# Placement of the tanh and gate steps of the feed-forward half inside the unit loop, on the scalar and vector engines

A Trainium2 kernel in raw Bass, reviewed for correctness before it was run.

## The reference

~~~python
import numpy as np
import jax
import jax.numpy as jnp
def _softmax(x, axis=-1):
    return jax.nn.softmax(x, axis=axis)
def _gelu(x):
    return jax.nn.gelu(x, approximate=True)
def _silu(x):
    return jax.nn.silu(x)
def _sigmoid(x):
    return jax.nn.sigmoid(x)
def _layernorm(x, axis=-1, eps=1e-05):
    m = jnp.mean(x, axis=axis, keepdims=True)
    v = jnp.var(x, axis=axis, keepdims=True)
    return (x - m) / jnp.sqrt(v + eps)
def _scatter_add(tgt, idx, src, axis=0):
    return tgt.at[idx].add(src)
def _segment_sum(src, seg, n):
    return jax.ops.segment_sum(src, seg, n)
kernel_name = 'mk_xattn_ffn_d1_seqx_r4_f5fc03'
def setup_inputs(seed: int=0):
    np.random.seed(seed)
    _w = jnp.asarray
    def _rec_inputs():
        import jax
        import jax.numpy as jnp
        _rk = jax.random.key(seed)
        x = -0.0002928 + 1 * jax.random.normal(jax.random.fold_in(_rk, 1), (8, 256, 512), jnp.float32)
        _lenS = 256 - jax.random.randint(jax.random.fold_in(_rk, 7), (8,), 0, max(1, 256 // 4) + 1, jnp.int32)
        _lenS2 = 256 - jax.random.randint(jax.random.fold_in(_rk, 8), (8,), 0, max(1, 256 // 4) + 1, jnp.int32)
        _ctx_2048P = jax.random.normal(jax.random.fold_in(_rk, 11), (8, 16, 512), jnp.float32)
        _ctx_2048c = jax.random.dirichlet(jax.random.fold_in(_rk, 511), 0.3 * jnp.ones((16,), jnp.float32), (8, 256))
        _ctx_2048t = jnp.einsum('bsk,bkd->bsd', _ctx_2048c, _ctx_2048P)
        _ctx_2048t = _ctx_2048t * jax.lax.rsqrt(jnp.mean(jnp.square(_ctx_2048t)) + 1e-12) * 0.953939
        ctx_2048 = -1.39393e-06 + 0.999914 * (_ctx_2048t + 0.3 * jax.random.normal(jax.random.fold_in(_rk, 611), (8, 256, 512), jnp.float32))
        return (x, ctx_2048)
    x, ctx_2048 = _rec_inputs()
    def _L0_xattn_setup():
        import jax, jax.numpy as jnp
        import numpy as np
        B, S, E, NH = (2, 256, 512, 16)
        DH = E // NH
        EPS = 1e-06
        def _mlstm_forward(q, k, v, Wi, bi, Wf, bf, ln_scale):
            b, s, e = q.shape
            nh = Wi.shape[1]
            dh = e // nh
            x = jnp.concatenate([q, k, v], axis=-1)
            ig = (x @ Wi + bi).transpose(0, 2, 1)[..., None]
            fg = (x @ Wf + bf).transpose(0, 2, 1)[..., None]
            split = lambda t: t.reshape(b, s, nh, dh).transpose(0, 2, 1, 3)
            qh, kh, vh = (split(q), split(k), split(v))
            log_f = jax.nn.log_sigmoid(fg)
            log_f_cum = jnp.concatenate([jnp.zeros((b, nh, 1, 1), q.dtype), jnp.cumsum(log_f, axis=2)], axis=2)
            fg_mat = log_f_cum - jnp.transpose(log_f_cum, (0, 1, 3, 2))
            ltr = jnp.tril(jnp.ones((s, s), dtype=bool))
            log_fg = jnp.where(ltr, fg_mat[:, :, 1:, 1:], -jnp.inf)
            log_D = log_fg + jnp.transpose(ig, (0, 1, 3, 2))
            max_log_D = jnp.max(log_D, axis=-1, keepdims=True)
            D = jnp.exp(log_D - max_log_D)
            qk = jnp.einsum('bhsd,bhtd->bhst', qh, kh) / jnp.sqrt(jnp.asarray(dh, q.dtype))
            C = qk * D
            normalizer = jnp.maximum(jnp.abs(C.sum(-1, keepdims=True)), jnp.exp(-max_log_D))
            Cn = C / (normalizer + EPS)
            h = jnp.einsum('bhst,bhtd->bhsd', Cn, vh)
            mu = h.mean(-1, keepdims=True)
            var = ((h - mu) ** 2).mean(-1, keepdims=True)
            hn = (h - mu) * jax.lax.rsqrt(var + EPS)
            hn = hn * ln_scale.reshape(1, nh, 1, dh)
            return hn.transpose(0, 2, 1, 3).reshape(b, s, e)
        key = jax.random.key(seed)
        ks = jax.random.split(key, 6)
        q = jax.random.normal(ks[0], (B, S, E), dtype=jnp.float32)
        k = jax.random.normal(ks[1], (B, S, E), dtype=jnp.float32)
        v = jax.random.normal(ks[2], (B, S, E), dtype=jnp.float32)
        Wi = jax.random.normal(ks[3], (3 * E, NH), dtype=jnp.float32) * 0.02
        bi = jax.random.normal(ks[4], (NH,), dtype=jnp.float32) * 0.1
        Wf = jax.random.normal(ks[5], (3 * E, NH), dtype=jnp.float32) * 0.02
        bf = jnp.linspace(3.0, 6.0, NH, dtype=jnp.float32)
        ln_scale = jnp.ones((E,), dtype=jnp.float32)
        return {'q': q, 'k': k, 'v': v, 'Wi': Wi, 'bi': bi, 'Wf': Wf, 'bf': bf, 'ln_scale': ln_scale}
    _L0_xattn_all = _L0_xattn_setup()
    _L0_xattn_in = {k: v for k, v in _L0_xattn_all.items() if k in ('Wi', 'bi', 'Wf', 'bf', 'ln_scale')}
    del _L0_xattn_all
    def _L0_ffn_setup():
        import jax, jax.numpy as jnp
        import numpy as np
        _FP4_LUT = jnp.array([0.0, 0.5, 1.0, 1.5, 2.0, 3.0, 4.0, 6.0, -0.0, -0.5, -1.0, -1.5, -2.0, -3.0, -4.0, -6.0], dtype=jnp.float32)
        GROUP_SIZE = 128
        EPS = 1e-06
        def _dequant_fp4(packed_i32, scales_f16, group_size):
            out_f, in_p = packed_i32.shape
            w = packed_i32.astype(jnp.uint32)
            shifts = jnp.arange(8, dtype=jnp.uint32) * 4
            nib = w[:, :, None] >> shifts & jnp.uint32(15)
            vals = _FP4_LUT[nib.astype(jnp.int32)].reshape(out_f, in_p * 8)
            s = scales_f16.astype(jnp.float32).T
            s_full = jnp.repeat(s, group_size, axis=1)
            return vals * s_full
        key = jax.random.key(seed)
        k1, k2, k3, k4, k5 = jax.random.split(key, 5)
        B, S, H, I = (4, 512, 512, 1408)
        x = jax.random.normal(k1, (B, S, H), dtype=jnp.float32)
        gate_up_packed = jax.random.randint(k2, (2 * I, H // 8), 0, 2147483647, dtype=jnp.int32)
        gate_up_scales = jax.random.uniform(k3, (H // GROUP_SIZE, 2 * I), dtype=jnp.float32).astype(jnp.float16)
        down_packed = jax.random.randint(k4, (H, I // 8), 0, 2147483647, dtype=jnp.int32)
        down_scales = jax.random.uniform(k5, (I // GROUP_SIZE, H), dtype=jnp.float32).astype(jnp.float16)
        return {'x': x, 'gate_up_packed': gate_up_packed, 'gate_up_scales': gate_up_scales, 'down_packed': down_packed, 'down_scales': down_scales}
    _L0_ffn_all = _L0_ffn_setup()
    _L0_ffn_in = {k: v for k, v in _L0_ffn_all.items() if k in ('gate_up_packed', 'gate_up_scales', 'down_packed', 'down_scales')}
    del _L0_ffn_all
    return {'x': x, 'ctx_2048': ctx_2048, 'L0_xattn_Wi': _L0_xattn_in['Wi'], 'L0_xattn_bi': _L0_xattn_in['bi'], 'L0_xattn_Wf': _L0_xattn_in['Wf'], 'L0_xattn_bf': _L0_xattn_in['bf'], 'L0_xattn_ln_scale': _L0_xattn_in['ln_scale'], 'L0_ffn_gate_up_packed': _L0_ffn_in['gate_up_packed'], 'L0_ffn_gate_up_scales': _L0_ffn_in['gate_up_scales'], 'L0_ffn_down_packed': _L0_ffn_in['down_packed'], 'L0_ffn_down_scales': _L0_ffn_in['down_scales']}
def reference(x, ctx_2048, L0_xattn_Wi, L0_xattn_bi, L0_xattn_Wf, L0_xattn_bf, L0_xattn_ln_scale, L0_ffn_gate_up_packed, L0_ffn_gate_up_scales, L0_ffn_down_packed, L0_ffn_down_scales):
    import jax
    import jax.numpy as jnp
    def _L0_xattn_ref(q, k, v, Wi, bi, Wf, bf, ln_scale):
        import jax, jax.numpy as jnp
        import numpy as np
        B, S, E, NH = (2, 256, 512, 16)
        DH = E // NH
        EPS = 1e-06
        def _mlstm_forward(q, k, v, Wi, bi, Wf, bf, ln_scale):
            b, s, e = q.shape
            nh = Wi.shape[1]
            dh = e // nh
            x = jnp.concatenate([q, k, v], axis=-1)
            ig = (x @ Wi + bi).transpose(0, 2, 1)[..., None]
            fg = (x @ Wf + bf).transpose(0, 2, 1)[..., None]
            split = lambda t: t.reshape(b, s, nh, dh).transpose(0, 2, 1, 3)
            qh, kh, vh = (split(q), split(k), split(v))
            log_f = jax.nn.log_sigmoid(fg)
            log_f_cum = jnp.concatenate([jnp.zeros((b, nh, 1, 1), q.dtype), jnp.cumsum(log_f, axis=2)], axis=2)
            fg_mat = log_f_cum - jnp.transpose(log_f_cum, (0, 1, 3, 2))
            ltr = jnp.tril(jnp.ones((s, s), dtype=bool))
            log_fg = jnp.where(ltr, fg_mat[:, :, 1:, 1:], -jnp.inf)
            log_D = log_fg + jnp.transpose(ig, (0, 1, 3, 2))
            max_log_D = jnp.max(log_D, axis=-1, keepdims=True)
            D = jnp.exp(log_D - max_log_D)
            qk = jnp.einsum('bhsd,bhtd->bhst', qh, kh) / jnp.sqrt(jnp.asarray(dh, q.dtype))
            C = qk * D
            normalizer = jnp.maximum(jnp.abs(C.sum(-1, keepdims=True)), jnp.exp(-max_log_D))
            Cn = C / (normalizer + EPS)
            h = jnp.einsum('bhst,bhtd->bhsd', Cn, vh)
            mu = h.mean(-1, keepdims=True)
            var = ((h - mu) ** 2).mean(-1, keepdims=True)
            hn = (h - mu) * jax.lax.rsqrt(var + EPS)
            hn = hn * ln_scale.reshape(1, nh, 1, dh)
            return hn.transpose(0, 2, 1, 3).reshape(b, s, e)
        return _mlstm_forward(q, k, v, Wi, bi, Wf, bf, ln_scale)
    def _L0_ffn_ref(x, gate_up_packed, gate_up_scales, down_packed, down_scales):
        import jax, jax.numpy as jnp
        import numpy as np
        _FP4_LUT = jnp.array([0.0, 0.5, 1.0, 1.5, 2.0, 3.0, 4.0, 6.0, -0.0, -0.5, -1.0, -1.5, -2.0, -3.0, -4.0, -6.0], dtype=jnp.float32)
        GROUP_SIZE = 128
        EPS = 1e-06
        def _dequant_fp4(packed_i32, scales_f16, group_size):
            out_f, in_p = packed_i32.shape
            w = packed_i32.astype(jnp.uint32)
            shifts = jnp.arange(8, dtype=jnp.uint32) * 4
            nib = w[:, :, None] >> shifts & jnp.uint32(15)
            vals = _FP4_LUT[nib.astype(jnp.int32)].reshape(out_f, in_p * 8)
            s = scales_f16.astype(jnp.float32).T
            s_full = jnp.repeat(s, group_size, axis=1)
            return vals * s_full
        I = gate_up_packed.shape[0] // 2
        w_gu = _dequant_fp4(gate_up_packed, gate_up_scales, GROUP_SIZE)
        w_down = _dequant_fp4(down_packed, down_scales, GROUP_SIZE)
        gate_up = jnp.einsum('bsh,oh->bso', x, w_gu)
        gate, up = (gate_up[..., :I], gate_up[..., I:])
        h = jax.nn.silu(gate) * up
        y = jnp.einsum('bsi,hi->bsh', h, w_down)
        rms = jnp.sqrt(jnp.mean(y * y, axis=-1, keepdims=True) + EPS)
        return y / rms
    x = x + _L0_xattn_ref(_layernorm(x, axis=-1), ctx_2048, ctx_2048, L0_xattn_Wi, L0_xattn_bi, L0_xattn_Wf, L0_xattn_bf, L0_xattn_ln_scale)
    x = x + _L0_ffn_ref(_layernorm(x, axis=-1), L0_ffn_gate_up_packed, L0_ffn_gate_up_scales, L0_ffn_down_packed, L0_ffn_down_scales)
    return x
_drawn_inputs = setup_inputs
def setup_inputs(seed=0):
    import zlib
    import numpy as np
    out = dict(_drawn_inputs(seed))
    spreads = {'L0_xattn_ln_scale': (1.0, 0.2)}
    factors = {'L0_xattn_bi': 64.0}
    for name, (base, spread) in spreads.items():
        noise = np.random.default_rng([zlib.crc32(name.encode()), seed]).standard_normal(out[name].shape)
        drawn = base * np.exp(spread * noise) if base else spread * noise
        out[name] = jnp.asarray(drawn.astype(out[name].dtype))
    for name, factor in factors.items():
        out[name] = (out[name] * factor).astype(out[name].dtype)
    return out
~~~

## The kernel before

This version passed the check below.

Parts that the change does not touch are left out, as marked.

~~~python
from contextlib import ExitStack
import concourse.bass as bass
from concourse import mybir
F32 = mybir.dt.float32
F16 = mybir.dt.float16
I32 = mybir.dt.int32
ALU = mybir.AluOpType
ACT = mybir.ActivationFunctionType
AX = mybir.AxisListType
P = 128
B, S, E, NH = 8, 256, 512, 16
DH = E // NH
PAIRS = B // 2
TT = 2 * S // P
KT = E // P
HG = P // DH
I = 1408
FT = I // P
GU = 2 * FT
NW = E // 8
DW = I // 8
BLKS = 2
UNITS = 2 * KT
PX = 1024.0
EPS_LN = 1e-5
EPS = 1e-6
FP4_SCALE = 16384.0
SIGN_MASK = 0x80008000 - (1 << 32)
MAGN_MASK = 0x0E000E00
VAR_MAX = 1e38
RSQRT_START = float(0x5F3759DF)
GROWS = DH + NH
GSIDE = 64
TDEEP = 4
SCORES_AT = tuple(2 * u + 1 for u in range(UNITS))
SCORES = {h: u for u, h in enumerate(SCORES_AT)}
EXPS = {h - 2: u for u, h in enumerate(SCORES_AT) if u}
MASKS = {0: 0, **EXPS}
VALUES = {h + 1: u for u, h in enumerate(SCORES_AT)}
READ_O = {h + 2: u for u, h in enumerate(SCORES_AT)}
ADD = {h + 2: u for u, h in enumerate(SCORES_AT)}
SQUARES = {SCORES_AT[-2] + 3: 0, SCORES_AT[-1] + 3: 1}
SPARE = 19
PARTS = ((0, 1), (2,), (3,))
GU_PREP = {0: range(5), 1: range(5, 7), 2: range(7, 9), 3: range(9, FT)}
DN_PREP = {6: range(4), 7: range(4, 8), 8: range(8, FT)}
DN_WORDS_AT = 2
# ... lines 48 to 63 left out
def xattn_ffn(nc, x, ctx, ctxT, Wi, bi, Wf, bf, ln_scale, gu_packed, gu_scales, dn_packed, dn_scales, out):
# ... lines 65 to 68 left out
    negm_dram = nc.dram_tensor("negm_dram", (2 * NH, S), F32, kind="Internal").ap()
    es = ExitStack()
    with es:
        def sb(name, shape, dt=F32):
            return es.enter_context(nc.sbuf_tensor(name, shape, dt))
        def sem(name):
            return es.enter_context(nc.semaphore(name))
# ... lines 76 to 140 left out
        pf = es.enter_context(nc.psum_tensor("pf", [P, 4, 512], F32))
        pq = es.enter_context(nc.psum_tensor("pq", [P, 3, 512], F32))
        po = es.enter_context(nc.psum_tensor("po", [P, 512], F32))
# ... lines 144 to 409 left out
                                   ).then_inc(h_ready, 1)
            def down(q, part):
                pool.wait_ge(ms_ready, 3 * q + part + 1)
                c = slice(PARTS[part][0], PARTS[part][-1] + 1)
                pool.tensor_tensor(yr[:, c], ms[:, c], neghalf[:, c], ALU.pow).then_inc(yr_ready, 1)
            def iteration(p, q, n):
                for h in range(GU):
                    if q is not None:
                        sum_t(q, h)
                        if h % 2 == 1 and h > 1:
                            gated(q, h // 2 - 1)
                    if p is not None and h in MASKS:
                        mask(p, MASKS[h])
                    if q is None and h == 14:
                        rstd1(n)
                if q is None:
                    post(p)
                    norm2(p)
                    centre_v(n)
                    return
                if q is not None:
                    gated(q, FT - 1)
                if n is not None:
                    rstd1(n)
                if p is not None:
                    post(p)
                    norm2(p)
                if n is not None:
                    centre_v(n)
                if q is not None:
                    down(q, 0)
                    down(q, 1)
                    down(q, 2)
            setup()
            rstd1(0)
            centre_v(0)
            iteration(0, None, 1)
            for p in range(1, PAIRS - 1):
                iteration(p, p - 1, p + 1)
            iteration(PAIRS - 1, PAIRS - 2, None)
            iteration(None, PAIRS - 1, None)
        @block.scalar
        def _(act):
            chain = Chain(act, act_g)
            def read_xT(p):
                for m in range(KT):
                    act.wait_ge(xT_done, KT * p + m + 1)
                    if m == 0 and not (isinstance(p, int) and p == 0):
                        act.wait_ge(qk_done, UNITS * p)
                        act.wait_ge(pv_done, UNITS * p)
                    act.activation(xT[:, m], pq[:, m % 2], ACT.Copy).then_inc(xT_read, 1)
            def softplus(p):
                chain.start(p)
                act.wait_ge(absf_ready, p + 1)
                chain.link(act.activation(lf[:, 1], lf[:, 0], ACT.Exp, scale=-1.0))
                act.activation(lf[:, 2], lf[:, 1], ACT.Ln, bias=1.0).then_inc(softp_ready, 1)
            def floors(p):
                act.wait_ge(aT_ready, p + 1)
                if not (isinstance(p, int) and p == 0):
                    act.wait_ge(hvar_ready, p)
                act.activation(floor[:].rearrange("q b c h -> q c b h"),
                               pm[:, 4 * NH:8 * NH].rearrange("q (c b h) -> q c b h", c=2, b=2),
                               ACT.Exp).then_inc(floor_ready, 1)
                act.activation(decay[:].rearrange("q b h -> q (b h)"), pm[:, 8 * NH:10 * NH], ACT.Exp
                               ).then_inc(floor_ready, 1)
            def exps(p, u, half):
                hg, b = u // 2, u % 2
                if half == 0:
                    act.wait_ge(s_negm[u % 4], 32 * p + 16 * (u // 4) + 16)
                    act.wait_ge(aT_ready, p + 1)
                    if u >= 2:
                        act.wait_ge(pv_done, UNITS * p + u - 1)
                    elif not (isinstance(p, int) and p == 0):
                        act.wait_ge(hvar_ready, p)
                for hh in range(HG // 2):
                    h = 2 * half + hh
                    bh = b * NH + hg * HG + h
                    for c in range(BLKS):
                        last = act.activation(dmat[:, u % 2, half, c, hh], negm[:, u % 4, h, c * P:(c + 1) * P],
                                              ACT.Exp, bias=aT[:, c, bh:bh + 1])
                last.then_inc(exp_done, 1)
            def read_o(p, u):
                hg, b = u // 2, u % 2
                act.wait_ge(pv_done, UNITS * p + u + 1)
                act.activation(tok[:, 2 * b:2 * b + 2, hg * HG:(hg + 1) * HG, :].rearrange(
                                   "q c h d -> q c (h d)"),
                               po[:, 0:2 * HG * (DH + 1)].rearrange("q (c n) -> q c n", c=2),
                               ACT.Copy).then_inc(o_read, 1)
            def squares(p, b):
                act.wait_ge(o_whole, UNITS * p + UNITS - 1 + b)
                act.wait_ge(pv_done, UNITS * p + UNITS - 1 + b)
                g = slice(b * 2 * NH, (b + 1) * 2 * NH)
                act.activation(osq[:, g], tok[:].rearrange("q t h d -> q (t h) d")[:, g, 0:DH], ACT.Square
                               ).then_inc(osq_ready, 1)
            def read_yT(p):
                for n in range(KT):
                    act.wait_ge(yT_done, KT * p + n + 1)
                    if n == 0 and not (isinstance(p, int) and p == 0):
                        act.wait_ge(pu_done, 8 * FT * p)
                    act.activation(yT[:, 0, n], bank_y(p, n), ACT.Copy).then_inc(yh_ready, 1)
            def scale_t(q, h):
                o = h // 2 + h % 2 * FT
                if h >= TDEEP:
                    act.wait_ge(tsum_ready, 2 * FT * q + h - TDEEP + 1)
                for g in range(2):
                    act.wait_ge(pu_done, 8 * FT * q + 4 * h + g + 1)
                    act.activation(ts[:, h % TDEEP, g], bank(q, h, g), ACT.Copy,
                                   scale=gu_scale[:, g * GU + o:g * GU + o + 1]).then_inc(t_ready, 1)
            def tanh(q, j):
                act.wait_ge(tsum_ready, 2 * FT * q + 2 * j + 1)
                if j >= 2:
                    act.wait_ge(h_ready, FT * q + j - 1)
                act.activation(th[:, j % 2], ffn[:, 4 + j % 2], ACT.Tanh, scale=0.5).then_inc(th_ready, 1)
            def down(q, tt):
                act.wait_ge(dn_done, TT * q + tt + 1)
                if tt == 0:
                    act.wait_ge(h_ready, FT * q + FT)
                if tt > 0:
                    act.wait_ge(ss_ready, TT * q + tt)
                act.activation(th[:, 0], pf[:, tt], ACT.Square, accum_out=ssq[:, tt:tt + 1]
                               ).then_inc(ss_ready, 1)
            def read_scales():
                act.wait_ge(sc_done, 1)
                act.activation(gu_scale[:].rearrange("q (g w o) -> q g w o", g=KT, w=2)[:, :, 0],
                               pf[:, 0].bitcast(F16)[:, 0:KT * GU].rearrange(
                                   "q (g w o) -> q g w o", g=KT, w=2)[:, :, 0],
                               ACT.Copy, scale=1.0 / PX).then_inc(sc_ready, 1)
                act.activation(gu_scale[:].rearrange("q (g w o) -> q g w o", g=KT, w=2)[:, :, 1],
                               pf[:, 0].bitcast(F16)[:, 0:KT * GU].rearrange(
                                   "q (g w o) -> q g w o", g=KT, w=2)[:, :, 1],
                               ACT.Copy, scale=0.5 / PX).then_inc(sc_ready, 1)
                act.activation(dn_scale[:], pf[:, 1].bitcast(F16)[:, 0:FT * KT], ACT.Copy,
                               scale=FP4_SCALE).then_inc(sc_ready, 1)
            def prepare(j):
                for n in GU_PREP.get(j, ()):
                    act.wait_ge(gut_done, n + 1)
                    act.activation(gu_val[:, 2 * n:2 * n + 2].rearrange("q o g k -> q (o g k)"),
                                   pf[:, n % 4].bitcast(F16), ACT.Copy, scale=FP4_SCALE).then_inc(gut_read, 1)
                for n in DN_PREP.get(j, ()):
                    act.wait_ge(dnt_done, n + 1)
                    act.activation(w_down[:, n], pf[:, n % 4], ACT.Copy).then_inc(dnt_read, 1)
            def iteration(p, q, n):
                for h in range(GU):
                    if q is not None:
                        scale_t(q, h)
                    elif h % 2 == 0 and h > 0:
                        prepare(h // 2)
                    if p is not None and h in READ_O:
                        read_o(p, READ_O[h])
                    if q is not None:
                        if h % 2 == 0 and h > 0:
                            tanh(q, h // 2 - 1)
                    if p is not None:
                        if h in EXPS:
                            exps(p, EXPS[h], 0)
                            if q is None:
                                exps(p, EXPS[h], 1)
                        if q is not None and h - 1 in EXPS:
                            exps(p, EXPS[h - 1], 1)
                        if h in SQUARES:
                            squares(p, SQUARES[h])
                if q is not None:
                    tanh(q, FT - 1)
                if q is not None:
                    down(q, 0)
                if n is not None:
                    read_xT(n)
                    softplus(n)
                if q is not None:
                    down(q, 1)
                    down(q, 2)
                if q is None:
                    read_yT(p)
                if n is not None:
                    floors(n)
                if p is not None and q is not None:
                    read_yT(p)
                if n is not None:
                    exps(n, 0, 0)
                    exps(n, 0, 1)
                if q is not None:
                    down(q, 3)
            read_xT(0)
            read_scales()
            softplus(0)
            prepare(0)
            floors(0)
            exps(0, 0, 0)
            exps(0, 0, 1)
            iteration(0, None, 1)
            for p in range(1, PAIRS - 1):
                iteration(p, p - 1, p + 1)
            iteration(PAIRS - 1, PAIRS - 2, None)
            iteration(None, PAIRS - 1, None)
        @block.tensor
        def _(pe):
            def turn_x(p):
                first = isinstance(p, int) and p <= 1
                pe.wait_ge(xn_ready, p + 1)
                if not (isinstance(p, int) and p == 0):
                    pe.wait_ge(prod_done, 2 * UNITS * p)
                    pe.wait_ge(later_ready, UNITS * p)
                if not first:
                    pe.wait_ge(t_ready, 4 * FT * (p - 1))
                for m in range(KT):
                    if m >= 2:
                        pe.wait_ge(xT_read, KT * p + m - 1)
                    for tt in range(TT):
                        last = pe.transpose(pq[:, m % 2, tt * P:(tt + 1) * P], xg[:, tt, m * P:(m + 1) * P],
                                            ident[:])
                    last.then_inc(xT_done, 1)
            def gate_sums(p):
                pe.wait_ge(xT_read, KT * (p + 1))
                pe.wait_ge(s_ctxT, 16 * KT * (p + 1))
                if isinstance(p, int) and p == 0:
                    pe.wait_ge(wg_ready, 1)
                elif not (isinstance(p, int) and p == 1):
                    pe.wait_ge(acc_ready, 4 * FT * (p - 1))
                for k in range(KT):
                    for side in range(2):
                        r = side * GSIDE
                        last = pe.matmul(pm[r:r + GROWS, :], w_gate[:, side * KT + k], xT[:, side * KT + k],
                                         start=(k == 0), stop=(k == KT - 1))
                last.then_inc(g_done, 1)
            def turn_back(p):
                pe.wait_ge(am_ready, 2 * p + 2)
                take_wait(pe)
                for w in range(2):
                    for c in range(2):
                        for b in range(2):
                            k = (2 * (2 * w + c) + b) * NH
                            last = pe.transpose(pm[:, k:k + NH], am[:, w, b * S + c * P:b * S + (c + 1) * P],
                                                ident[0:NH, 0:NH])
                for b in range(2):
                    last = pe.transpose(pm[:, (8 + b) * NH:(9 + b) * NH], lf[:, 0, b * S + P:(b + 1) * S],
                                        ident[0:NH, 0:NH])
                last.then_inc(back_done, 1)
            def scores(p, q, u, hh):
                hg, b = u // 2, u % 2
                if u == 0 and hh == 0:
                    pe.wait_ge(floor_ready, 2 * p + 2)
                if hh == 0:
                    pe.wait_ge(xT_read, KT * p + hg + 1)
                    if u > 0:
                        pe.wait_ge(prod_done, 2 * UNITS * p + 2 * u)
                    elif q is not None:
                        pe.wait_ge(t_ready, 4 * FT * q + 1)
                        pe.wait_ge(acc_ready, 4 * FT * q + 1)
                else:
                    pe.wait_ge(qk_half, UNITS * p + u + 1)
                for blk in range(BLKS):
                    t0 = b * S + blk * P
                    for half in range(2):
                        r = slice((2 * half + hh) * DH, (2 * half + hh + 1) * DH)
                        c = (blk * 2 + hh) * P
                        last = pe.matmul(pq[:, 2 * half, c:c + P], xT[r, KT + hg, t0:t0 + P],
                                         xT[r, hg, t0:t0 + P], start=True, stop=True)
                last.then_inc(qk_done if hh else qk_half, 1)
            def state_sums(p, q, u):
                hg, b = u // 2, u % 2
                pe.wait_ge(vw_ready, 2 * UNITS * p + 2 * u + 2)
                if u > 0:
                    pe.wait_ge(later_ready, UNITS * p + u)
                elif q is not None:
                    pe.wait_ge(t_ready, 4 * FT * q + 2)
                pe.matmul(pq[:, 1, 0:HG * (DH + 1)], ctx_sb[:, 2 * b, hg * P:(hg + 1) * P],
                          vw[:, u % 2].rearrange("q h d -> q (h d)"), start=True, stop=True
                          ).then_inc(st_done, 1)
            def values(p, q, u):
                hg, b = u // 2, u % 2
                if u == 0 and q is not None:
                    pe.wait_ge(acc_ready, 4 * FT * q + 2)
                if u == 0:
                    pe.wait_ge(v_ready, TT * p + TT)
                if u > 0:
                    pe.wait_ge(o_read, UNITS * p + u)
                elif not (isinstance(p, int) and p == 0):
                    pe.wait_ge(o_read, UNITS * p)
                for half in range(2):
                    pe.wait_ge(prod_done, 2 * UNITS * p + 2 * u + 1 + half)
                    for s in range(BLKS):
                        for hh in range(2):
                            h = 2 * half + hh
                            pe.matmul(po[:, (s * HG + h) * (DH + 1):(s * HG + h + 1) * (DH + 1)],
                                      dmat[:, u % 2, half, s, hh], v_sb[:, 2 * b + s, hg * HG + h],
                                      start=True, stop=True)
                pe.wait_ge(state_ready, UNITS * p + u + 1)
                pe.matmul(pq[:, 1, HG * (DH + 1):2 * HG * (DH + 1)], xT[:, hg, b * S + P:(b + 1) * S],
                          state[:, u % 2].rearrange("q h d -> q (h d)"), start=True, stop=True
                          ).then_inc(pv_done, 1)
            def turn_y(p):
                pe.wait_ge(yn_ready, p + 1)
                if p < PAIRS - 1:
                    pe.wait_ge(xT_read, KT * (p + 2))
                else:
                    pe.wait_ge(prod_done, 2 * UNITS * (p + 1))
                    pe.wait_ge(later_ready, UNITS * (p + 1))
                    pe.wait_ge(t_ready, 4 * FT * p)
                for n in range(KT):
                    if n >= 2:
                        pe.wait_ge(yh_ready, KT * p + n - 1)
# ... lines 711 to 714 left out
                    last.then_inc(yT_done, 1)
            def ffn_up(q, h):
                if h == 0:
                    pe.wait_ge(yh_ready, KT * q + KT)
# ... lines 719 to 787 left out
            def iteration(p, q, n):
                for h in range(GU):
                    if q is not None:
                        ffn_up(q, h)
                    elif h % 2 == 0 and h > 0:
                        prepare(h // 2)
# ... lines 794 to 833 left out
        def _(dve):
# ... lines 835 to 913 left out
                    "q (h d) -> q h d", h=HG), own_rows[:], ALU.mult).then_inc(state_ready, 1)
            def later_part(p, u):
                hg, b = u // 2, u % 2
                dve.wait_ge(pv_done, UNITS * p + u + 1)
                if u == 0:
                    dve.wait_ge(floor_ready, 2 * p + 2)
                dve.tensor_tensor(later[:, u % 2], pq[:, 1, HG * (DH + 1):2 * HG * (DH + 1)].rearrange(
                                      "q (h d) -> q h d", h=HG),
                                  decay[:, b, hg * HG:(hg + 1) * HG].unsqueeze(2).to_broadcast(
                                      [P, HG, DH + 1]), ALU.mult).then_inc(later_ready, 1)
            def add_later(p, u):
                hg, b = u // 2, u % 2
                dve.wait_ge(o_read, UNITS * p + u + 1)
                dve.wait_ge(later_ready, UNITS * p + u + 1)
                o = tok[:, 2 * b + 1, hg * HG:(hg + 1) * HG, :]
                dve.tensor_tensor(o, o, later[:, u % 2], ALU.add).then_inc(o_whole, 1)
            def post(p):
                link = po_steps.link
                po_steps.start(p)
                sums = tok[:].rearrange("q t h d -> q (t h) d")
                dve.wait_ge(o_whole, UNITS * p + UNITS)
                link(dve.scalar_tensor_tensor(hn[:, 0], sums[:, :, DH], -1.0, sums[:, :, DH],
                                              ALU.mult, ALU.max))
                link(dve.tensor_tensor(hn[:, 1], hn[:, 0], floor[:].rearrange("q b c h -> q (b c h)"),
                                       ALU.max))
                link(dve.tensor_scalar(hn[:, 1], hn[:, 1], EPS, None, ALU.add))
                link(dve.tensor_tensor(hn[:, 2], hn[:, 1], hn[:, 1], ALU.mult))
                dve.wait_ge(osq_ready, 2 * p + 2)
                link(dve.tensor_reduce(hn[:, 0], osq, AX.X, ALU.add))
                link(dve.tensor_scalar(hn[:, 1], hn[:, 0], 1.0 / DH, None, ALU.mult))
                dve.scalar_tensor_tensor(hn[:, 3], hn[:, 2], EPS, hn[:, 1], ALU.mult, ALU.add
                                         ).then_inc(hvar_ready, 1)
                dve.wait_ge(hvar_ready, p + 1)
                link(dve.tensor_scalar(hn[:, 3], hn[:, 3], VAR_MAX, None, ALU.min))
                link(dve.tensor_scalar(hn[:, 0].bitcast(I32), hn[:, 3].bitcast(I32), 1, None,
                                       ALU.logical_shift_right))
                link(dve.tensor_scalar(hr[:].bitcast(I32), hn[:, 0].bitcast(I32), -1.0, RSQRT_START,
                                       ALU.mult, ALU.add))
                for _ in range(3):
                    link(dve.tensor_tensor(hn[:, 0], hr[:], hr[:], ALU.mult))
                    link(dve.scalar_tensor_tensor(hn[:, 1], hn[:, 0], -0.5, hn[:, 3], ALU.mult, ALU.mult))
                    link(dve.scalar_tensor_tensor(hr[:], hn[:, 1], 1.5, hr[:], ALU.add, ALU.mult))
                for tt in range(TT):
                    dve.wait_ge(ols_ready, TT * p + tt + 1)
                    o = tok[:, tt, :, 0:DH]
                    r = hr[:, tt * NH:(tt + 1) * NH].unsqueeze(2).to_broadcast([P, NH, DH])
                    dve.tensor_tensor(o, o, r, ALU.mult).then_inc(oscaled, 1)
            def norm2_sums(p):
                for tt in range(TT):
                    dve.wait_ge(x1_ready, TT * p + tt + 1)
                    stats(po_steps, x_sb[:, tt], 1, tt)
                po_steps.wait()
                dve.tensor_scalar(vv[:, 1], mv[:, 1, :, 1], EPS_LN, None, ALU.add).then_inc(var2_ready, 1)
            def norm2(p):
                dve.wait_ge(rstd2_ready, p + 1)
                po_steps.link(dve.tensor_scalar(rk[:], rs[:, 1], PX, None, ALU.mult))
                for tt in range(TT):
                    last = dve.tensor_scalar(yn[:, tt].rearrange("q (w i h) -> q w h i", i=4, h=2),
                                             x_sb[:, tt].rearrange("q (w h i) -> q w h i", i=4, h=2),
                                             mv[:, 1, tt, 0:1], rk[:, tt:tt + 1], ALU.subtract, ALU.mult)
                last.then_inc(yn_ready, 1)
            def low_yT(p):
                for n in range(KT):
                    dve.wait_ge(yh_ready, KT * p + n + 1)
                    dve.tensor_tensor(yT[:, 1, n], bank_y(p, n), yT[:, 0, n], ALU.subtract
                                      ).then_inc(yl_ready, 1)
            def ffn_up(q, h, p, u):
                j, w = h // 2, h % 2
                o = j + w * FT
                acc = ffn[:, 4 + 2 * w + j % 2]
                if w == 1 and j >= 2:
                    dve.wait_ge(h_ready, FT * q + j - 1)
                dve.wait_ge(t_ready, 4 * FT * q + 2 * h + 1)
                dve.wait_ge(pu_done, 8 * FT * q + 4 * h + 3)
                dve.scalar_tensor_tensor(acc, bank(q, h, 2), gu_scale[:, 2 * GU + o:2 * GU + o + 1],
                                         ts[:, h % TDEEP, 0], ALU.mult, ALU.add).then_inc(acc_ready, 1)
                dve.wait_ge(pu_done, 8 * FT * q + 4 * h + 4)
                dve.wait_ge(acc_ready, 4 * FT * q + 2 * h + 1)
                dve.scalar_tensor_tensor(acc, bank(q, h, 3), gu_scale[:, 3 * GU + o:3 * GU + o + 1],
                                         acc, ALU.mult, ALU.add).then_inc(acc_ready, 1)
                if u is not None:
                    products(p, u, range(2))
                    keep_state(p, u)
            def gate(q, j):
                dve.wait_ge(th_ready, FT * q + j + 1)
                dve.scalar_tensor_tensor(th[:, j % 2], th[:, j % 2], 1.0, ffn[:, 4 + j % 2],
                                         ALU.add, ALU.mult).then_inc(gg_ready, 1)
            def down(q, part):
                tiles = PARTS[part]
                c = slice(tiles[0], tiles[-1] + 1)
                dve.wait_ge(ss_ready, TT * q + tiles[-1] + 1)
                dve.tensor_scalar(ms[:, c], ssq[:, c], 1.0 / E, EPS, ALU.mult, ALU.add).then_inc(ms_ready, 1)
                dve.wait_ge(yr_ready, 3 * q + part + 1)
                dve.wait_ge(s_res, 16 * q + 16)
                for tt in tiles:
                    dve.scalar_tensor_tensor(x_res[:, tt], pf[:, tt], yr[:, tt:tt + 1], x_res[:, tt],
                                             ALU.mult, ALU.add).then_inc(o_ready, 1)
            own = [0]
            def step(ins):
                ins.then_inc(dve_w, 1)
                own[0] += 1
                dve.wait_ge(dve_w, own[0])
            def decode(words, dst, a, bb, i):
                step(dve.tensor_scalar(a, words, 12 - 4 * i, SIGN_MASK, ALU.logical_shift_left,
                                       ALU.bitwise_and))
                if i < 3:
                    step(dve.tensor_scalar(bb, words, 9 - 4 * i, MAGN_MASK, ALU.logical_shift_left,
                                           ALU.bitwise_and))
                else:
                    step(dve.tensor_scalar(bb, words, 3, MAGN_MASK, ALU.logical_shift_right,
                                           ALU.bitwise_and))
                step(dve.tensor_tensor(dst(i), a, bb, ALU.bitwise_or))
                if i == 3:
                    dve.sem_inc(fp4_ready, 1)
            def gate_weights():
                dve.wait_ge(s_const, 16 * 7)
                dve.wait_ge(const_ready, 9)
                dve.tensor_tensor(w_gate[:, KT:2 * KT], w_gate[:, KT:2 * KT], w_gate[:, 2 * KT:3 * KT],
                                  ALU.add).then_inc(wg_ready, 1)
            def prepare_up(j):
                dve.wait_ge(s_words, 32)
                o = slice(j * FT, (j + 1) * FT)
                a, bb = (bits[:, k * FT * NW:(k + 1) * FT * NW].rearrange("q (o w) -> q o w", o=FT)
                         for k in range(2))
                for i in range(4):
                    decode(gu_words[:, o], lambda i: gu_bits[:, o, :, i], a, bb, i)
            def prepare_down(j):
                if j < 4:
                    dve.wait_ge(xT_done, KT)
                    a, bb = (bits[:, k * KT * DW:(k + 1) * KT * DW].rearrange("q (o w) -> q o w", o=KT)
                             for k in range(2))
                    decode(dn_words, lambda i: dn_bits[:, :, :, i], a, bb, j)
                    return
                if j == 4:
                    dve.wait_ge(gut_done, FT)
                    dve.wait_ge(sc_ready, 3)
                o = j - 4
                for i in range(4):
                    s = dn_scale[:].rearrange("q (g o) -> q g o", o=KT)[:, :, o]
                    dve.tensor_tensor(
                        dn_f32[:, o].rearrange("q (g w h i) -> q i g w h", g=FT, h=2, i=4)[:, i],
                        dn_fp4[:, o, i], s.unsqueeze(2).unsqueeze(3).to_broadcast([P, FT, 16, 2]),
                        ALU.mult).then_inc(dn32_ready, 1)
            def iteration(p, q, n):
                for h in range(GU):
                    u = SCORES.get(h) if p is not None else None
                    if u is not None and q is None:
                        products(p, u, range(BLKS))
                        keep_state(p, u)
                    if q is not None:
                        if h % 2 == 0 and h > 0:
                            gate(q, h // 2 - 1)
                        ffn_up(q, h, p, u)
                    elif DN_WORDS_AT <= h < DN_WORDS_AT + 8:
                        prepare_down(h - DN_WORDS_AT)
                    if p is not None and h in VALUES:
                        later_part(p, VALUES[h])
                    if p is not None and h in ADD:
                        add_later(p, ADD[h])
                    if q is None and 11 <= h < 11 + TT:
                        norm1_sums(n, (h - 11,))
                    if q is None and h == 11 + TT:
                        norm1(n)
                if q is None:
                    post(p)
                    v_means(n)
                    norm2_sums(p)
                    gate_rows(n)
                    norm2(p)
                    scans(n)
                    low_yT(p)
                    read_a(n)
                    return
                if q is not None:
                    gate(q, FT - 1)
                if n is not None:
                    norm1_sums(n)
                    norm1(n)
                if p is not None:
                    post(p)
                if n is not None:
                    gate_rows(n)
                if p is not None:
                    norm2_sums(p)
                if n is not None:
                    scans(n)
                if p is not None:
                    norm2(p)
                if n is not None:
                    v_means(n)
                    read_a(n)
                if p is not None:
                    low_yT(p)
                if q is not None:
                    down(q, 0)
                    down(q, 1)
                    down(q, 2)
            norm1_sums(0)
            norm1(0)
            v_means(0)
            gate_weights()
            prepare_up(0)
            gate_rows(0)
            scans(0)
            read_a(0)
            prepare_up(1)
            iteration(0, None, 1)
            dve.sem_inc(o_ready, TT)
            for p in range(1, PAIRS - 1):
                iteration(p, p - 1, p + 1)
            iteration(PAIRS - 1, PAIRS - 2, None)
            iteration(None, PAIRS - 1, None)
_INS = ["x", "ctx_2048", "ctx_T", "L0_xattn_Wi", "L0_xattn_bi", "L0_xattn_Wf", "L0_xattn_bf", "L0_xattn_ln_scale",
        "L0_ffn_gate_up_packed", "L0_ffn_gate_up_scales", "L0_ffn_down_packed", "L0_ffn_down_scales"]
def kernel(**inputs):
    import numpy as _np
    import concourse.bacc as _bacc
    from concourse import mybir as _mybir
    from concourse.bass_utils import run_bass_kernel_spmd as _run
    nc = _bacc.Bacc("TRN2", target_bir_lowering=False, num_devices=1)
    arrays, args = {}, []
    inputs = dict(inputs, ctx_T=_np.asarray(inputs["ctx_2048"]).transpose(0, 2, 1))
    for name in _INS:
        a = _np.ascontiguousarray(inputs[name])
        arrays[f"in_{name}"] = a
        args.append(nc.dram_tensor(f"in_{name}", a.shape, _mybir.dt.from_np(a.dtype), kind="ExternalInput").ap())
    args.append(nc.dram_tensor("out_0", (B, S, E), F32, kind="ExternalOutput").ap())
    xattn_ffn(nc, *args)
    r = _run(nc, [arrays], core_ids=[0])
    return r.results[0]["out_0"]
~~~

## The change

The feed-forward half runs 22 steps per pair, alternating gate and up columns. ACT takes the tanh of a finished gate tile, DVE forms (tanh + 1) · gate, and Pool multiplies by the up tile. The change moves `tanh(q, j)` and `gate(q, j)` from step 2j+2 to step 2j+3, and on DVE puts the gate after `ffn_up`. DVE then frees the PSUM banks for the next matmuls before it turns to SiLU work, and both steps fall in the step where Pool runs `gated(q, j)`.

~~~diff
--- before.py
+++ after.py
@@ -556,9 +556,9 @@
                         prepare(h // 2)
                     if p is not None and h in READ_O:
                         read_o(p, READ_O[h])
                     if q is not None:
-                        if h % 2 == 0 and h > 0:
+                        if h % 2 == 1 and h > 1:
                             tanh(q, h // 2 - 1)
                     if p is not None:
                         if h in EXPS:
                             exps(p, EXPS[h], 0)
@@ -1060,11 +1060,11 @@
                     if u is not None and q is None:
                         products(p, u, range(BLKS))
                         keep_state(p, u)
                     if q is not None:
-                        if h % 2 == 0 and h > 0:
+                        ffn_up(q, h, p, u)
+                        if h % 2 == 1 and h > 1:
                             gate(q, h // 2 - 1)
-                        ffn_up(q, h, p, u)
                     elif DN_WORDS_AT <= h < DN_WORDS_AT + 8:
                         prepare_down(h - DN_WORDS_AT)
                     if p is not None and h in VALUES:
                         later_part(p, VALUES[h])
~~~

## The check

The check is the build for the chip, then a run in the instruction-level simulator with its race detector on. The run must end, and the outputs must be finite and agree with the reference within bounds. The ways it can end:

A. it passes
B. a data race: two accesses to the same memory (SBUF, PSUM or DRAM) that nothing orders, a PSUM bank conflict among them
C. a semaphore race: a wait that different increments can meet, or an increment or clear that is not ordered with a wait and can change what the wait sees
D. deadlock or hang: instructions wait on each other for ever, whether the build finds the cycle, the simulator stops, or the run times out
E. NaN or inf turns up in an output or on the way
F. wrong values: finite, but they differ from the reference by more than the check allows
G. a read of memory that was never written or still holds another tile's data, or an access out of bounds
H. the build refuses the kernel: no space, an operand or instruction that the hardware rules do not allow, or a check of the builder such as low-precision accumulation
I. the chip stops the program with an error

## The review, before the run

**Trip counts.** `GU` is 22 and `FT` is 11. The old condition fired at h = 2, 4, …, 20 and gave j = 0..9. The new one fires at h = 3, 5, …, 21 and gives `h // 2 - 1` = 0..9. The call with `FT - 1` after the loop supplies j = 10. Both `th_ready` and `gg_ready` still rise 11 times per pair, in order of j, each from one engine. Pool's `gated(q, h // 2 - 1)` already runs at odd h > 1.

**Gate accumulator, `ffn[:, 4 + j % 2]`.** DVE writes it at h = 2j, Pool's `sum_t(2j)` adds to it, and ACT's tanh and DVE's gate read it. `ffn_up(q, 2j+4)` overwrites it, and for w = 0 that call waits on no reader.
- Gate j now runs at h = 2j+3, still ahead of that write in DVE order.
- `dve.wait_ge(th_ready, FT * q + j + 1)` orders ACT's read. Tanh's own `tsum_ready` wait orders Pool's addition.
- The DVE read itself is the doubtful place. Before, two `ffn_up` calls with `acc_ready` self-waits lay between gate j and the overwrite. Now at most `add_later` does, and its waits do not cover the gate.
- What remains is a same-engine write after read. DVE is a strict FIFO, and the Trainium skill's "VectorE: DVE Perf Modes" says the next operation starts only once the pipe has emptied. The stale results it reports are reads after writes. The later write cannot pass the earlier read, but a detector that demands a semaphore here would object.

**Up accumulator, `ffn[:, 6 + j % 2]`.** `ffn_up(q, 2j+3)` waits `h_ready >= FT*q + j`, which is `gated(j-1)` on Pool at h = 2j+1. That needs gate j-1 on DVE at h = 2j+1, which is already behind, so there is no cycle. The wait covers the Pool reader.

**`th[:, j % 2]`.** Tanh j waits `h_ready >= FT*q + j - 1`, so `gated(j-2)` has read the slot. For the next q, `down(q, 0)` waited for all 11 `h_ready` increments.

**Cycles.**
- Gate j waits for tanh j, which now follows `scale_t(2j+3)` and `read_o(p, j)` on ACT.
- `scale_t(2j+3)` needs `sum_t(2j-1)`, which is earlier on Pool.
- `read_o(p, j)` needs `pv_done` of unit j. That rests on products and state from DVE at h = 2j+1, not on gate j.
- `ffn_up(2j+3)` also runs `products` and `keep_state` for unit j+1. Their exponentials are issued on ACT at h = 2j+1 and 2j+2, and Pool's mask at h = 2j+1. Pool's mask follows `gated(j-1)`, whose gate is on DVE at h = 2j+1.
- `squares(p, 0)` at ACT h = 16 needs `add_later(6)` at DVE h = 15, behind gate 6, which needs tanh 6 at ACT h = 15. `squares(p, 1)` at h = 18 needs gate 7 and tanh 7 at 17. Both come earlier.
- At the tail, `ffn_up(21)` needs `gated(8)`, hence gate 8 at h = 19.

**Orderings that the old tanh wait might have supplied.**
- `read_o(p, 0)` at h = 3 now precedes tanh 0. The earlier users of `tok` are covered because ACT already waited `yT_done` of the previous pair, which follows `yn_ready`, the norm and `x1_ready`.
- `exps(p, u, 1)` at h = 2u loses the tanh before it. Half 0 already waited `pv_done` or `hvar_ready` for the whole `dmat[:, u % 2]`.
- `ts` reuse has its own `tsum_ready` wait in `scale_t`.
- `later[:, u % 2]` still has several `ffn_up` self-waits between the read and the rewrite.

**PSUM.** Bank reuse is governed by `t_ready`, `acc_ready`, `prod_done`, `later_ready` and `o_read`, among others, whose places are unchanged. The moved steps touch only SBUF.

**Numerics and build.** Operands, shapes and dtypes are identical, and no allocation changes. The same values are computed in the same arithmetic order.

Least trust: gate j immediately before `ffn_up(q, 2j+4)` on the shared gate accumulator.

A 0.81, B 0.11, C 0.01, D 0.04, E 0.005, F 0.015, G 0.005, H 0.003, I 0.002.

Forecast: A

## The result

The version failed with a data race.

~~~text
RaceCondition: Single-core race (core 0)
WRITE(ffn) without proper synchronization with prior op READ(ffn) which is DVE instruction #212, but this WRITE is only synchronized with DVE instructions through #207.
Prior Instruction I-5353 : DVE TensorScalarPtr wait:S[th_ready]>=1 out=[dt.float32@th_set:[[1024, 128], [1, 512]]] in=[dt.float32@th_set:[[1024, 128], [1, 512]], 1, dt.float32@ffn_set+2048:[[4096, 128], [1, 512]]] op0=AluOpType.add reverse0=False op1=AluOpType.mult reverse1=False apply_transpose=False is_tensor_scalar_addr=False is_scalar_tensor_tensor=True is_tensor_tensor_scan=False negate_second_output=False  update:S[gg_ready]++1
Current Instruction I-5359 : DVE TensorScalarPtr wait:S[pu_done]>=19 out=[dt.float32@ffn_set+2048:[[4096, 128], [1, 512]]] in=[dt.float32@pf_set+1024:[[2048, 128], [1, 512]], dt.float32@gu_scale_set+46:[[88, 128], [1, 1]], dt.float32@ts_set:[[4096, 128], [1, 512]]] op0=AluOpType.mult reverse0=False op1=AluOpType.add reverse1=False apply_transpose=False is_tensor_scalar_addr=False is_scalar_tensor_tensor=True is_tensor_tensor_scan=False negate_second_output=False  update:S[acc_ready]++1
~~~

## The repair

A later version passed the same check. Against the failing version:

~~~diff
--- before.py
+++ after.py
@@ -975,18 +975,20 @@
             def low_yT(p):
                 for n in range(KT):
                     dve.wait_ge(yh_ready, KT * p + n + 1)
                     dve.tensor_tensor(yT[:, 1, n], bank_y(p, n), yT[:, 0, n], ALU.subtract
                                       ).then_inc(yl_ready, 1)
             def ffn_up(q, h, p, u):
                 j, w = h // 2, h % 2
                 o = j + w * FT
                 acc = ffn[:, 4 + 2 * w + j % 2]
+                if w == 0 and j >= 2:
+                    dve.wait_ge(gg_ready, FT * q + j - 1)
                 if w == 1 and j >= 2:
                     dve.wait_ge(h_ready, FT * q + j - 1)
                 dve.wait_ge(t_ready, 4 * FT * q + 2 * h + 1)
                 dve.wait_ge(pu_done, 8 * FT * q + 4 * h + 3)
                 dve.scalar_tensor_tensor(acc, bank(q, h, 2), gu_scale[:, 2 * GU + o:2 * GU + o + 1],
                                          ts[:, h % TDEEP, 0], ALU.mult, ALU.add).then_inc(acc_ready, 1)
                 dve.wait_ge(pu_done, 8 * FT * q + 4 * h + 4)
                 dve.wait_ge(acc_ready, 4 * FT * q + 2 * h + 1)
                 dve.scalar_tensor_tensor(acc, bank(q, h, 3), gu_scale[:, 3 * GU + o:3 * GU + o + 1],
~~~

## Why

The fault is a same-engine write after read on the gate accumulator, with no semaphore wait that orders the two accesses.

**Which trip.** The prior instruction waits `S[th_ready]>=1`. In `dve.wait_ge(th_ready, FT * q + j + 1)` that is q = 0, j = 0, so it is `gate(0, 0)`, which reads `ffn_set+2048`. With 512 elements per tile, 2048 is tile 4, that is `ffn[:, 4 + j % 2]` with j = 0.

The current instruction waits `S[pu_done]>=19`. In `8 * FT * q + 4 * h + 3` that is q = 0, h = 4. Its scale column is `gu_scale_set+46`, and `2 * GU + o` = 44 + 2 gives o = 2. So it is the first write of `ffn_up(0, 4)`: w = 0, j = 2, and again tile 4.

**Order before the change.** DVE ran `gate(0, 0)` at h = 2, ahead of `ffn_up` of that step. Then `ffn_up(0, 2)` and `ffn_up(0, 3)` followed. Each contains `dve.wait_ge(acc_ready, 4 * FT * q + 2 * h + 1)`, here for 5 and 7. Each waits for a DVE instruction issued after the gate, and so covered the gate's read before h = 4 overwrote the tile. Those waits exist for the accumulator's second term; they protected the gate only by position.

**Order after the change.** At h = 3 `ffn_up(0, 3)` comes first, then `gate(0, 0)`, then `add_later` of unit 0, then `ffn_up(0, 4)`. Four waits stand between the gate and the write:
- `o_read` is raised by ACT.
- `later_ready` is raised by the DVE instruction of `later_part` at h = 2, before the gate.
- `t_ready` is raised by ACT.
- `pu_done` belongs to PE.

None of them orders the write behind instruction #212. The self-wait in `ffn_up(0, 4)` comes only after its first write. Hence "only synchronized with DVE instructions through #207". Which instruction #207 is, the text shown does not settle.

By the same count, gate j at h = 2j+3 meets the write at h = 2j+4 for j = 0 to 8 in every pair. The tool shows only the first meeting.

Both halves of the DVE edit are needed for the fault. With the gate at odd h but ahead of `ffn_up`, or at even h but behind it, one `ffn_up` self-wait would still lie between gate and overwrite. Neither variant was run.

**The repair.** `if w == 0 and j >= 2:` with `dve.wait_ge(gg_ready, FT * q + j - 1)` removes the race. Gate increments `gg_ready` once per j, so this value means gates 0 to j−2 of pair q have completed. Gate j−2 is the last reader of `ffn[:, 4 + j % 2]`. For the reported case it is `gg_ready >= 1`, raised by the very instruction the message names.

The wait cannot block for ever: gate j−2 is issued at h = 2j−1, before the waiter at h = 2j. It is a real ordering on completion and does not merely silence the check. The guard `j >= 2` leaves out the first two tiles of each pair. The passing run shows that the earlier pair's readers are covered there by other waits.

The existing `w == 1` wait on `h_ready` protects the up accumulator and has nothing to do with this fault. The repair keeps tanh's move on ACT, so that move was harmless for the check.

## On a chip

No run on a chip is shown. "VectorE: DVE Perf Modes" in the Trainium skill reports stale data for same-engine reads after writes and warns that the pipe flush is no visibility fence, but it reports nothing for a write after a read. Since DVE is in order and both instructions stream the same 512 elements, harm looks unlikely but is not excluded, so the complaint may be the checker's alone.

## The review in hindsight

The review found the exact place and named it as deserving least trust: "gate j immediately before `ffn_up(q, 2j+4)` on the shared gate accumulator." It also saw that two `acc_ready` self-waits had been lost and that the waits of `add_later` "do not cover the gate". It then chose A with B at 0.11.

The weak point is "The later write cannot pass the earlier read, but a detector that demands a semaphore here would object." Its second half was right. The check includes the race detector, so the question was whether the detector counts program order on one engine as ordering. The review let the argument about hardware stand in for an answer.

The code held evidence. In `decode`, `step(dve.tensor_tensor(dst(i), a, bb, ALU.bitwise_or))` makes DVE wait for its own instruction before the next `decode` overwrites `a` and `bb`. For i < 3 the only visible need for that wait is a same-engine write after read. Where a kernel that passes with such waits loses the last one between a read and the overwrite, a race is the better forecast.

The cited flush was also read too strongly: the same page says it is not a data-visibility fence and that a following operation which is not held starts earlier.

The rest holds: the trip counts, the absence of cycles and the `th` and up-accumulator orderings. The repaired version keeps all the moves and passes.

## What to carry to other kernels

When an instruction is moved within one engine's stream, list the self-waits that used to lie between it and the next overwrite of what it reads, and check that one which waits for the moved instruction, or for a compute instruction issued after it, still does; `later_ready` here lay between and covered an earlier instruction. A wait written for another purpose may have been the only ordering. The race detector here did not accept program order on one engine as ordering a write behind a read. The overwrite needs an explicit drain of its engine after the reader, or a wait that cannot be met before the reader has completed, whether directly or through a chain of waits on other engines.
